# First full version of the DLRM tower in raw Bass: embedding gather, split-float32r bilinear interaction, PSUM-reduced z, three-layer MLP

A Trainium2 kernel in raw Bass, reviewed for correctness before it was run.

## The reference

~~~python
import numpy as np
import jax
import jax.numpy as jnp
def _softmax(x, axis=-1):
    return jax.nn.softmax(x, axis=axis)
def _gelu(x):
    return jax.nn.gelu(x, approximate=True)
def _silu(x):
    return jax.nn.silu(x)
def _sigmoid(x):
    return jax.nn.sigmoid(x)
def _layernorm(x, axis=-1, eps=1e-05):
    m = jnp.mean(x, axis=axis, keepdims=True)
    v = jnp.var(x, axis=axis, keepdims=True)
    return (x - m) / jnp.sqrt(v + eps)
def _scatter_add(tgt, idx, src, axis=0):
    return tgt.at[idx].add(src)
def _segment_sum(src, seg, n):
    return jax.ops.segment_sum(src, seg, n)
kernel_name = 'mk_dlrm_tower_d1_rec_r8_8f5d8a'
def setup_inputs(seed: int=0):
    np.random.seed(seed)
    _w = jnp.asarray
    def _rec_inputs():
        import jax
        import jax.numpy as jnp
        _tk = jax.random.key(seed)
        dense_ctx = jax.random.normal(jax.random.fold_in(_tk, 190), (512, 16), jnp.float32)
        ids = jnp.stack([jax.random.randint(jax.random.fold_in(_tk, 200 + f), (512,), 0, v, jnp.int32) for f, v in enumerate([1000, 1250, 1250, 1250, 125000, 1000, 125000, 125000, 1000, 1250, 1000, 1000, 1000, 1250, 1250, 12500, 1250, 12500, 12500, 1000, 1000, 12500, 1250, 1000, 1250, 1000, 12500, 1000, 1250, 12500, 12500, 1250, 1250, 1000, 1000, 1000, 1250, 1250, 1000, 1250])], axis=1)
        tbl_0 = 0.05 * jax.random.normal(jax.random.fold_in(_tk, 500 + 0), (1000, 64), jnp.float32)
        tbl_1 = 0.05 * jax.random.normal(jax.random.fold_in(_tk, 500 + 1), (1250, 64), jnp.float32)
        tbl_2 = 0.05 * jax.random.normal(jax.random.fold_in(_tk, 500 + 2), (1250, 64), jnp.float32)
        tbl_3 = 0.05 * jax.random.normal(jax.random.fold_in(_tk, 500 + 3), (1250, 64), jnp.float32)
        tbl_4 = 0.05 * jax.random.normal(jax.random.fold_in(_tk, 500 + 4), (125000, 64), jnp.float32)
        tbl_5 = 0.05 * jax.random.normal(jax.random.fold_in(_tk, 500 + 5), (1000, 64), jnp.float32)
        tbl_6 = 0.05 * jax.random.normal(jax.random.fold_in(_tk, 500 + 6), (125000, 64), jnp.float32)
        tbl_7 = 0.05 * jax.random.normal(jax.random.fold_in(_tk, 500 + 7), (125000, 64), jnp.float32)
        tbl_8 = 0.05 * jax.random.normal(jax.random.fold_in(_tk, 500 + 8), (1000, 64), jnp.float32)
        tbl_9 = 0.05 * jax.random.normal(jax.random.fold_in(_tk, 500 + 9), (1250, 64), jnp.float32)
        tbl_10 = 0.05 * jax.random.normal(jax.random.fold_in(_tk, 500 + 10), (1000, 64), jnp.float32)
        tbl_11 = 0.05 * jax.random.normal(jax.random.fold_in(_tk, 500 + 11), (1000, 64), jnp.float32)
        tbl_12 = 0.05 * jax.random.normal(jax.random.fold_in(_tk, 500 + 12), (1000, 64), jnp.float32)
        tbl_13 = 0.05 * jax.random.normal(jax.random.fold_in(_tk, 500 + 13), (1250, 64), jnp.float32)
        tbl_14 = 0.05 * jax.random.normal(jax.random.fold_in(_tk, 500 + 14), (1250, 64), jnp.float32)
        tbl_15 = 0.05 * jax.random.normal(jax.random.fold_in(_tk, 500 + 15), (12500, 64), jnp.float32)
        tbl_16 = 0.05 * jax.random.normal(jax.random.fold_in(_tk, 500 + 16), (1250, 64), jnp.float32)
        tbl_17 = 0.05 * jax.random.normal(jax.random.fold_in(_tk, 500 + 17), (12500, 64), jnp.float32)
        tbl_18 = 0.05 * jax.random.normal(jax.random.fold_in(_tk, 500 + 18), (12500, 64), jnp.float32)
        tbl_19 = 0.05 * jax.random.normal(jax.random.fold_in(_tk, 500 + 19), (1000, 64), jnp.float32)
        tbl_20 = 0.05 * jax.random.normal(jax.random.fold_in(_tk, 500 + 20), (1000, 64), jnp.float32)
        tbl_21 = 0.05 * jax.random.normal(jax.random.fold_in(_tk, 500 + 21), (12500, 64), jnp.float32)
        tbl_22 = 0.05 * jax.random.normal(jax.random.fold_in(_tk, 500 + 22), (1250, 64), jnp.float32)
        tbl_23 = 0.05 * jax.random.normal(jax.random.fold_in(_tk, 500 + 23), (1000, 64), jnp.float32)
        tbl_24 = 0.05 * jax.random.normal(jax.random.fold_in(_tk, 500 + 24), (1250, 64), jnp.float32)
        tbl_25 = 0.05 * jax.random.normal(jax.random.fold_in(_tk, 500 + 25), (1000, 64), jnp.float32)
        tbl_26 = 0.05 * jax.random.normal(jax.random.fold_in(_tk, 500 + 26), (12500, 64), jnp.float32)
        tbl_27 = 0.05 * jax.random.normal(jax.random.fold_in(_tk, 500 + 27), (1000, 64), jnp.float32)
        tbl_28 = 0.05 * jax.random.normal(jax.random.fold_in(_tk, 500 + 28), (1250, 64), jnp.float32)
        tbl_29 = 0.05 * jax.random.normal(jax.random.fold_in(_tk, 500 + 29), (12500, 64), jnp.float32)
        tbl_30 = 0.05 * jax.random.normal(jax.random.fold_in(_tk, 500 + 30), (12500, 64), jnp.float32)
        tbl_31 = 0.05 * jax.random.normal(jax.random.fold_in(_tk, 500 + 31), (1250, 64), jnp.float32)
        tbl_32 = 0.05 * jax.random.normal(jax.random.fold_in(_tk, 500 + 32), (1250, 64), jnp.float32)
        tbl_33 = 0.05 * jax.random.normal(jax.random.fold_in(_tk, 500 + 33), (1000, 64), jnp.float32)
        tbl_34 = 0.05 * jax.random.normal(jax.random.fold_in(_tk, 500 + 34), (1000, 64), jnp.float32)
        tbl_35 = 0.05 * jax.random.normal(jax.random.fold_in(_tk, 500 + 35), (1000, 64), jnp.float32)
        tbl_36 = 0.05 * jax.random.normal(jax.random.fold_in(_tk, 500 + 36), (1250, 64), jnp.float32)
        tbl_37 = 0.05 * jax.random.normal(jax.random.fold_in(_tk, 500 + 37), (1250, 64), jnp.float32)
        tbl_38 = 0.05 * jax.random.normal(jax.random.fold_in(_tk, 500 + 38), (1000, 64), jnp.float32)
        tbl_39 = 0.05 * jax.random.normal(jax.random.fold_in(_tk, 500 + 39), (1250, 64), jnp.float32)
        _rk = jax.random.fold_in(_tk, 7)
        W_top1 = 0.0354441 * jax.random.normal(jax.random.fold_in(_tk, 801), (796, 512), jnp.float32)
        W_top2 = 0.0441942 * jax.random.normal(jax.random.fold_in(_tk, 802), (512, 256), jnp.float32)
        W_top3 = 0.0625 * jax.random.normal(jax.random.fold_in(_tk, 803), (256, 1), jnp.float32)
        b_top1 = jnp.zeros((512,), jnp.float32)
        b_top2 = jnp.zeros((256,), jnp.float32)
        return (dense_ctx, ids, tbl_0, tbl_1, tbl_2, tbl_3, tbl_4, tbl_5, tbl_6, tbl_7, tbl_8, tbl_9, tbl_10, tbl_11, tbl_12, tbl_13, tbl_14, tbl_15, tbl_16, tbl_17, tbl_18, tbl_19, tbl_20, tbl_21, tbl_22, tbl_23, tbl_24, tbl_25, tbl_26, tbl_27, tbl_28, tbl_29, tbl_30, tbl_31, tbl_32, tbl_33, tbl_34, tbl_35, tbl_36, tbl_37, tbl_38, tbl_39, W_top1, b_top1, W_top2, b_top2, W_top3)
    dense_ctx, ids, tbl_0, tbl_1, tbl_2, tbl_3, tbl_4, tbl_5, tbl_6, tbl_7, tbl_8, tbl_9, tbl_10, tbl_11, tbl_12, tbl_13, tbl_14, tbl_15, tbl_16, tbl_17, tbl_18, tbl_19, tbl_20, tbl_21, tbl_22, tbl_23, tbl_24, tbl_25, tbl_26, tbl_27, tbl_28, tbl_29, tbl_30, tbl_31, tbl_32, tbl_33, tbl_34, tbl_35, tbl_36, tbl_37, tbl_38, tbl_39, W_top1, b_top1, W_top2, b_top2, W_top3 = _rec_inputs()
    def _L0_rec_setup():
        import jax, jax.numpy as jnp
        import numpy as np
        B, N, E = (1024, 40, 64)
        P = N * (N - 1) // 2
        def _pair_indices(n):
            row, col = ([], [])
            for i in range(n - 1):
                for j in range(i + 1, n):
                    row.append(i)
                    col.append(j)
            return (np.asarray(row), np.asarray(col))
        key = jax.random.key(seed)
        k1, k2 = jax.random.split(key)
        inputs = jax.random.normal(k1, (B, N, E), dtype=jnp.float32)
        std = float(np.sqrt(2.0 / (E + E)))
        param = jax.random.normal(k2, (E, P, E), dtype=jnp.float32) * std
        return {'inputs': inputs, 'param': param}
    _L0_rec_all = _L0_rec_setup()
    _L0_rec_in = {k: v for k, v in _L0_rec_all.items() if k in ('param',)}
    del _L0_rec_all
    return {'dense_ctx': dense_ctx, 'ids': ids, 'tbl_0': tbl_0, 'tbl_1': tbl_1, 'tbl_2': tbl_2, 'tbl_3': tbl_3, 'tbl_4': tbl_4, 'tbl_5': tbl_5, 'tbl_6': tbl_6, 'tbl_7': tbl_7, 'tbl_8': tbl_8, 'tbl_9': tbl_9, 'tbl_10': tbl_10, 'tbl_11': tbl_11, 'tbl_12': tbl_12, 'tbl_13': tbl_13, 'tbl_14': tbl_14, 'tbl_15': tbl_15, 'tbl_16': tbl_16, 'tbl_17': tbl_17, 'tbl_18': tbl_18, 'tbl_19': tbl_19, 'tbl_20': tbl_20, 'tbl_21': tbl_21, 'tbl_22': tbl_22, 'tbl_23': tbl_23, 'tbl_24': tbl_24, 'tbl_25': tbl_25, 'tbl_26': tbl_26, 'tbl_27': tbl_27, 'tbl_28': tbl_28, 'tbl_29': tbl_29, 'tbl_30': tbl_30, 'tbl_31': tbl_31, 'tbl_32': tbl_32, 'tbl_33': tbl_33, 'tbl_34': tbl_34, 'tbl_35': tbl_35, 'tbl_36': tbl_36, 'tbl_37': tbl_37, 'tbl_38': tbl_38, 'tbl_39': tbl_39, 'W_top1': W_top1, 'b_top1': b_top1, 'W_top2': W_top2, 'b_top2': b_top2, 'W_top3': W_top3, 'L0_rec_param': _L0_rec_in['param']}
def reference(dense_ctx, ids, tbl_0, tbl_1, tbl_2, tbl_3, tbl_4, tbl_5, tbl_6, tbl_7, tbl_8, tbl_9, tbl_10, tbl_11, tbl_12, tbl_13, tbl_14, tbl_15, tbl_16, tbl_17, tbl_18, tbl_19, tbl_20, tbl_21, tbl_22, tbl_23, tbl_24, tbl_25, tbl_26, tbl_27, tbl_28, tbl_29, tbl_30, tbl_31, tbl_32, tbl_33, tbl_34, tbl_35, tbl_36, tbl_37, tbl_38, tbl_39, W_top1, b_top1, W_top2, b_top2, W_top3, L0_rec_param):
    import jax
    import jax.numpy as jnp
    def _L0_rec_ref(inputs, param):
        import jax, jax.numpy as jnp
        import numpy as np
        B, N, E = (1024, 40, 64)
        P = N * (N - 1) // 2
        def _pair_indices(n):
            row, col = ([], [])
            for i in range(n - 1):
                for j in range(i + 1, n):
                    row.append(i)
                    col.append(j)
            return (np.asarray(row), np.asarray(col))
        n = inputs.shape[1]
        rowidx, colidx = _pair_indices(n)
        p = inputs[:, rowidx]
        q = inputs[:, colidx]
        out = jnp.einsum('bie,fie,bif->bi', p, param, q)
        return out[:, None, :]
    e = jnp.stack([tbl_0[ids[:, 0]], tbl_1[ids[:, 1]], tbl_2[ids[:, 2]], tbl_3[ids[:, 3]], tbl_4[ids[:, 4]], tbl_5[ids[:, 5]], tbl_6[ids[:, 6]], tbl_7[ids[:, 7]], tbl_8[ids[:, 8]], tbl_9[ids[:, 9]], tbl_10[ids[:, 10]], tbl_11[ids[:, 11]], tbl_12[ids[:, 12]], tbl_13[ids[:, 13]], tbl_14[ids[:, 14]], tbl_15[ids[:, 15]], tbl_16[ids[:, 16]], tbl_17[ids[:, 17]], tbl_18[ids[:, 18]], tbl_19[ids[:, 19]], tbl_20[ids[:, 20]], tbl_21[ids[:, 21]], tbl_22[ids[:, 22]], tbl_23[ids[:, 23]], tbl_24[ids[:, 24]], tbl_25[ids[:, 25]], tbl_26[ids[:, 26]], tbl_27[ids[:, 27]], tbl_28[ids[:, 28]], tbl_29[ids[:, 29]], tbl_30[ids[:, 30]], tbl_31[ids[:, 31]], tbl_32[ids[:, 32]], tbl_33[ids[:, 33]], tbl_34[ids[:, 34]], tbl_35[ids[:, 35]], tbl_36[ids[:, 36]], tbl_37[ids[:, 37]], tbl_38[ids[:, 38]], tbl_39[ids[:, 39]]], axis=1)
    z = _L0_rec_ref(e, L0_rec_param)
    z = z.reshape(z.shape[0], -1)
    h = jnp.concatenate([z, dense_ctx], axis=1)
    h = jnp.maximum(h @ W_top1 + b_top1, 0.0)
    h = jnp.maximum(h @ W_top2 + b_top2, 0.0)
    y = h @ W_top3
    return y
_drawn_inputs = setup_inputs
def setup_inputs(seed=0):
    import zlib
    import numpy as np
    out = dict(_drawn_inputs(seed))
    spreads = {'b_top1': (0.0, 0.1), 'b_top2': (0.0, 0.1)}
    factors = {}
    for name, (base, spread) in spreads.items():
        noise = np.random.default_rng([zlib.crc32(name.encode()), seed]).standard_normal(out[name].shape)
        drawn = base * np.exp(spread * noise) if base else spread * noise
        out[name] = jnp.asarray(drawn.astype(out[name].dtype))
    for name, factor in factors.items():
        out[name] = (out[name] * factor).astype(out[name].dtype)
    return out
~~~

## The kernel

A first version; none has passed the check yet.

The kernel gathers 40 embedding tables, transposes them in pairs, and forms all 780 bilinear pair terms in 200 steps of two 128-wide tiles. Float32r high and low halves of weights and inputs keep the matmuls close to fp32 accuracy. Each product is summed over its partitions by selector matmuls into 32-row quadrants of one PSUM bank, and that bank is drained as seven z chunks. Rotating buffers and hand-placed semaphores let the five engines overlap, and a split-precision MLP finishes the tower.

~~~python
from contextlib import ExitStack
import concourse.bass as bass
from concourse import mybir
P = 128
BATCH = 512
TABLES = 40
EMB = 64
DENSE = 16
HID1 = 512
HID2 = 256
BLOCKS = TABLES // 2
ROWBLKS = BATCH // P
QUAD = 32
F32 = mybir.dt.float32
F32R = mybir.dt.float32r
I32 = mybir.dt.int32
ALU = mybir.AluOpType
ACT = mybir.ActivationFunctionType
def plan_steps():
    steps, ends = [], []
    for m in range(BLOCKS):
        steps += [("cross", m, j) for j in range(m)]
        if m % 2:
            steps.append(("diag", m - 1, m))
        ends.append(len(steps))
    return steps, ends
def tile_pairs():
    tiles = []
    for kind, m, j in plan_steps()[0]:
        if kind == "cross":
            tiles += [((2 * j, c), (2 * j + 1, c)) for c in (2 * m, 2 * m + 1)]
        else:
            tiles += [((2 * k, 2 * k + 1), None) for k in (m, j)]
    return tiles
STEPS, BLOCK_END = plan_steps()
NSTEPS = len(STEPS)
CHUNK = 5
CHUNKS = NSTEPS // CHUNK
BATCH_STEPS = 2
ZTILES = 2 * P // QUAD * QUAD // 4
ZSTEPS = ZTILES // 2
ZCHUNKS = -(-NSTEPS // ZSTEPS)
DENSE_ROW = 8
def z_row(tile, odd):
    chunk, at = divmod(tile, ZTILES)
    return chunk * P + (at % 4) * QUAD + 2 * (at // 4) + odd
RAW_SLOTS = 2
W_SLOTS = 3
X_SLOTS = 3
V_SLOTS = 3
PROD_SLOTS = 6
ROW_SLOTS = 3
def block_prep_at():
    at = {0: [0, 1]}
    for m in range(1, BLOCKS - 1):
        lead = 0 if m <= 6 else 6
        at.setdefault(BLOCK_END[m] - lead, []).append(m + 1)
    return at
def chunk_prep_at():
    at = {0: [0, 1]}
    for k in range(2, CHUNKS):
        at.setdefault(CHUNK * (k - 2) + 1, []).append(k)
    return at
def dlrm_tower(nc, dense_t, ids, tables, weights, w1, b1, w2, b2, w3, ident_in, out):
    assert NSTEPS % CHUNK == 0 and NSTEPS % BATCH_STEPS == 0
    prep_block, prep_chunk = block_prep_at(), chunk_prep_at()
    K1 = ZCHUNKS
    K2 = HID1 // P
    K3 = HID2 // P
    SPLIT_W1_AT = NSTEPS // 2
    with ExitStack() as ctx:
        def sb(name, shape, dt):
            return ctx.enter_context(nc.sbuf_tensor(name, shape, dt))
        def sem(name):
            return ctx.enter_context(nc.semaphore(name))
        ident = sb("ident", [P, P + 2 * QUAD], F32)
        selector = sb("selector", [P, 2 * QUAD], F32)
        ids_sb = sb("ids_sb", [P, ROWBLKS, TABLES], I32)
        rows = sb("rows", [P, ROW_SLOTS, ROWBLKS, 2, EMB], F32)
        x_t = sb("x_t", [P, BLOCKS, BATCH], F32)
        x_split = sb("x_split", [P, 2, 2, BATCH], F32R)
        x_dup = sb("x_dup", [P, X_SLOTS, 2, 2, BATCH], F32R)
        raw = sb("raw", [P, RAW_SLOTS, CHUNK * P], F32)
        w_high = sb("w_high", [P, 2, CHUNK * P], F32R)
        w_low = sb("w_low", [P, 2, CHUNK * P], F32R)
        w_st = sb("w_st", [P, W_SLOTS, 2, CHUNK * P], F32R)
        prod = sb("prod", [P, PROD_SLOTS, 2, BATCH], F32)
        z_high = sb("z_high", [P, K1, BATCH], F32R)
        z_low = sb("z_low", [P, K1, BATCH], F32R)
        w3_sb = sb("w3_sb", [P, K3], F32)
        b1_sb = sb("b1_sb", [P, K2], F32)
        b2_sb = sb("b2_sb", [P, K3], F32)
        dense_sb = sb("dense_sb", [DENSE, BATCH], F32)
        w1_raw = sb("w1_raw", [P, HID1], F32)
        w1_high = sb("w1_high", [P, K1, HID1], F32R)
        w1_low = sb("w1_low", [P, K1, HID1], F32R)
        w2_raw = sb("w2_raw", [P, HID2], F32)
        w2_high = sb("w2_high", [P, K2, HID2], F32R)
        w2_low = sb("w2_low", [P, K2, HID2], F32R)
        h1 = prod[:, 0:2, :, :].rearrange("p a b n -> p (a b) n")
        h1_high = x_dup[:, 0, :, :, :].rearrange("p a b n -> p (a b) n")
        h1_low = x_dup[:, 1, :, :, :].rearrange("p a b n -> p (a b) n")
        h2 = prod[:, 4, :, :]
        y_sb = prod[0:1, 5, 0, :]
        v_ps = ctx.enter_context(nc.psum_tensor("v_ps", [P, V_SLOTS, 2, BATCH], F32))
        z_ps = ctx.enter_context(nc.psum_tensor("z_ps", [P, BATCH], F32))
        t_ps = ctx.enter_context(nc.psum_tensor("t_ps", [P, BATCH], F32))
        h1_ps = v_ps[:, 0:2, :, :].rearrange("p a b n -> p (a b) n")
        h2_ps = v_ps[:, 2, :, :]
        y_ps = t_ps[0:1, :]
        consts_loaded = sem("consts_loaded")
        ids_loaded = sem("ids_loaded")
        mlp_loaded = sem("mlp_loaded")
        w1_loaded = [sem(f"w1_loaded{i}") for i in range(2)]
        w2_loaded = sem("w2_loaded")
        gathered = [sem(f"gathered{m}") for m in range(BLOCKS)]
        transposed = sem("transposed")
        x_copied = sem("x_copied")
        x_low_done = sem("x_low_done")
        x_dup_moved = [sem(f"x_dup_moved{i}") for i in range(X_SLOTS)]
        raw_loaded = [sem(f"raw_loaded{i}") for i in range(RAW_SLOTS)]
        w_high_done = sem("w_high_done")
        w_st_high = sem("w_st_high")
        w_low_done = sem("w_low_done")
        w_low_moved = [sem(f"w_low_moved{i}") for i in range(W_SLOTS)]
        v_done = sem("v_done")
        prod_done = sem("prod_done")
        reduced = sem("reduced")
        z_high_done = sem("z_high_done")
        z_low_done = sem("z_low_done")
        w1_high_done = sem("w1_high_done")
        w1_low_done = sem("w1_low_done")
        w2_high_done = sem("w2_high_done")
        w2_low_done = sem("w2_low_done")
        h1_summed = sem("h1_summed")
        h1_done = sem("h1_done")
        h1_high_done = sem("h1_high_done")
        h1_low_done = sem("h1_low_done")
        h2_summed = sem("h2_summed")
        h2_done = sem("h2_done")
        y_summed = sem("y_summed")
        y_done = sem("y_done")
        y_stored = sem("y_stored")
        block = ctx.enter_context(nc.Block())
        def selector_at(tile):
            first = QUAD - 1 - 2 * (tile % ZTILES // 4)
            return selector[:, first:first + QUAD]
        def blocks_before(t):
            return sum(len(v) for at, v in prep_block.items() if at <= t)
        @block.sync
        def _(sp):
            sp.dma_start(ids_sb[:, :, :], ids.rearrange("(k p) c -> p k c", p=P)).then_inc(ids_loaded, 16)
            sp.dma_start(ident[:, :], ident_in[:, 0:P + 2 * QUAD]).then_inc(consts_loaded, 16)
            sp.dma_start(selector[:, :], ident_in[:, P + 2 * QUAD:]).then_inc(consts_loaded, 16)
            sp.dma_start(dense_sb[:, :], dense_t).then_inc(consts_loaded, 16)
            def load_raw(k):
                if k >= RAW_SLOTS:
                    sp.wait_ge(w_high_done, k - RAW_SLOTS + 1)
                    sp.wait_ge(w_st_high, 2 * (k - RAW_SLOTS + 1))
                    sp.wait_ge(w_low_done, k - RAW_SLOTS + 1)
                sp.dma_start(raw[:, k % RAW_SLOTS, :], weights[:, k * CHUNK * P:(k + 1) * CHUNK * P]) \
                    .then_inc(raw_loaded[k % RAW_SLOTS], 16)
            def move_low(k):
                sp.wait_ge(w_low_done, k + 1)
                if k >= W_SLOTS:
                    sp.wait_ge(v_done, CHUNK * (k - W_SLOTS + 1))
                sp.dma_start(w_st[EMB:P, k % W_SLOTS, 0, :].bitcast(F32), w_low[0:EMB, k % 2, :].bitcast(F32)) \
                    .then_inc(w_low_moved[k % W_SLOTS], 16)
                sp.dma_start(w_st[0:EMB, k % W_SLOTS, 1, :].bitcast(F32), w_low[EMB:P, k % 2, :].bitcast(F32)) \
                    .then_inc(w_low_moved[k % W_SLOTS], 16)
            def duplicate(m):
                sp.wait_ge(x_copied, 2 * (m + 1))
                sp.wait_ge(x_low_done, m + 1)
                if m >= X_SLOTS:
                    sp.wait_ge(v_done, BLOCK_END[(m - X_SLOTS) | 1])
                for half in range(2):
                    for table in range(2):
                        sp.dma_start(x_dup[half * EMB:(half + 1) * EMB, m % X_SLOTS, table, :, :].bitcast(F32),
                                     x_split[table * EMB:(table + 1) * EMB, m % 2, :, :].bitcast(F32)) \
                            .then_inc(x_dup_moved[m % X_SLOTS], 16)
            for k in range(RAW_SLOTS):
                load_raw(k)
            for t in range(NSTEPS):
                for k in prep_chunk.get(t, []):
                    move_low(k)
                    if k + 1 >= RAW_SLOTS and k + 1 < CHUNKS:
                        load_raw(k + 1)
                for m in prep_block.get(t, []):
                    duplicate(m)
                if t == CHUNK:
                    sp.dma_start(b1_sb[:, :], b1).then_inc(mlp_loaded, 16)
                    sp.dma_start(b2_sb[:, :], b2).then_inc(mlp_loaded, 16)
                    sp.dma_start(w3_sb[:, :], w3).then_inc(mlp_loaded, 16)
                k = t - SPLIT_W1_AT
                if 0 <= k < K1:
                    if k >= 1:
                        sp.wait_ge(w1_high_done, k)
                        sp.wait_ge(w1_low_done, k)
                    sp.dma_start(w1_raw[:, :], w1[k * P:(k + 1) * P, :]).then_inc(w1_loaded[k % 2], 16)
                k -= K1
                if 0 <= k < K2:
                    if k >= 1:
                        sp.wait_ge(w2_high_done, k)
                        sp.wait_ge(w2_low_done, k)
                    sp.dma_start(w2_raw[:, :], w2[k * P:(k + 1) * P, :]).then_inc(w2_loaded, 16)
            sp.wait_ge(y_done, 1)
            sp.dma_start(out, y_sb).then_inc(y_stored, 16)
            sp.wait_ge(y_stored, 16)
        @block.gpsimd
        def _(pool):
            pool.wait_ge(ids_loaded, 16)
            for c in range(TABLES):
                m = c // 2
                if c % 2 == 0 and m >= ROW_SLOTS:
                    pool.wait_ge(transposed, m - ROW_SLOTS + 1)
                for k in range(ROWBLKS):
                    pool.indirect_dma_start(
                        rows[:, m % ROW_SLOTS, k, c % 2, :], None, tables[c],
                        bass.IndirectOffsetOnAxis(ap=ids_sb[:, k, c:c + 1], axis=0),
                    ).then_inc(gathered[m], 16)
            for k in range(K1):
                pool.wait_ge(w1_loaded[k % 2], 16 * (k // 2 + 1))
                pool.wait_ge(w1_high_done, k + 1)
                nc.gpsimd.tensor_tensor(w1_low[:, k, :], w1_raw[:, :], w1_high[:, k, :],
                                        ALU.subtract).then_inc(w1_low_done, 1)
            for k in range(K2):
                pool.wait_ge(w2_high_done, k + 1)
                nc.gpsimd.tensor_tensor(w2_low[:, k, :], w2_raw[:, :], w2_high[:, k, :],
                                        ALU.subtract).then_inc(w2_low_done, 1)
        @block.scalar
        def _(act):
            def split_chunk(k):
                act.wait_ge(raw_loaded[k % RAW_SLOTS], 16 * (k // RAW_SLOTS + 1))
                if k >= 2:
                    act.wait_ge(w_low_done, k - 1)
                nc.scalar.activation(w_high[:, k % 2, :], raw[:, k % RAW_SLOTS, :], ACT.Copy) \
                    .then_inc(w_high_done, 1)
                if k >= W_SLOTS:
                    act.wait_ge(v_done, CHUNK * (k - W_SLOTS + 1))
                for tile in range(2):
                    half = slice(tile * EMB, (tile + 1) * EMB)
                    nc.scalar.activation(w_st[half, k % W_SLOTS, tile, :], raw[half, k % RAW_SLOTS, :],
                                         ACT.Copy).then_inc(w_st_high, 1)
            def copy_block(m):
                act.wait_ge(transposed, m + 1)
                nc.scalar.activation(x_t[:, m, :], t_ps[:, :], ACT.Copy).then_inc(x_copied, 1)
                if m >= 2:
                    act.wait_ge(x_dup_moved[(m - 2) % X_SLOTS], 64 * ((m - 2) // X_SLOTS + 1))
                    act.wait_ge(x_low_done, m - 1)
                nc.scalar.activation(x_split[:, m % 2, 0, :], t_ps[:, :], ACT.Copy).then_inc(x_copied, 1)
            def z_chunk(n):
                act.wait_ge(reduced, min((n + 1) * ZSTEPS, NSTEPS) // BATCH_STEPS)
                nc.scalar.activation(z_high[:, n, :], z_ps[:, :], ACT.Copy).then_inc(z_high_done, 1)
            for t in range(NSTEPS):
                for k in prep_chunk.get(t, []):
                    split_chunk(k)
                for m in prep_block.get(t, []):
                    copy_block(m)
                if t >= ZSTEPS + 6 and (t - 6) % ZSTEPS == 0:
                    z_chunk((t - 6) // ZSTEPS - 1)
                k = t - SPLIT_W1_AT
                if 0 <= k < K1:
                    act.wait_ge(w1_loaded[k % 2], 16 * (k // 2 + 1))
                    nc.scalar.activation(w1_high[:, k, :], w1_raw[:, :], ACT.Copy).then_inc(w1_high_done, 1)
                k -= K1
                if 0 <= k < K2:
                    act.wait_ge(w2_loaded, 16 * (k + 1))
                    nc.scalar.activation(w2_high[:, k, :], w2_raw[:, :], ACT.Copy).then_inc(w2_high_done, 1)
            z_chunk(ZCHUNKS - 1)
            act.wait_ge(mlp_loaded, 48)
            for i in range(K2):
                act.wait_ge(h1_summed, i + 1)
                nc.scalar.activation(h1[:, i, :], h1_ps[:, i, :], ACT.Relu, bias=b1_sb[:, i:i + 1]) \
                    .then_inc(h1_done, 1)
                nc.scalar.activation(h1_high[:, i, :], h1_ps[:, i, :], ACT.Relu, bias=b1_sb[:, i:i + 1]) \
                    .then_inc(h1_high_done, 1)
            for i in range(K3):
                act.wait_ge(h2_summed, i + 1)
                nc.scalar.activation(h2[:, i, :], h2_ps[:, i, :], ACT.Relu, bias=b2_sb[:, i:i + 1]) \
                    .then_inc(h2_done, 1)
            act.wait_ge(y_summed, 1)
            nc.scalar.activation(y_sb, y_ps, ACT.Copy).then_inc(y_done, 1)
        @block.vector
        def _(dve):
            def low_chunk(k):
                dve.wait_ge(w_high_done, k + 1)
                if k >= 2:
                    dve.wait_ge(w_low_moved[(k - 2) % W_SLOTS], 32 * ((k - 2) // W_SLOTS + 1))
                nc.vector.tensor_tensor(w_low[:, k % 2, :], raw[:, k % RAW_SLOTS, :], w_high[:, k % 2, :],
                                        ALU.subtract).then_inc(w_low_done, 1)
            def low_block(m):
                dve.wait_ge(x_copied, 2 * (m + 1))
                if m >= 2:
                    dve.wait_ge(x_dup_moved[(m - 2) % X_SLOTS], 64 * ((m - 2) // X_SLOTS + 1))
                nc.vector.tensor_tensor(x_split[:, m % 2, 1, :], x_t[:, m, :], x_split[:, m % 2, 0, :],
                                        ALU.subtract).then_inc(x_low_done, 1)
            def z_chunk(n):
                dve.wait_ge(z_high_done, n + 1)
                nc.vector.tensor_tensor(z_low[:, n, :], z_ps[:, :], z_high[:, n, :], ALU.subtract) \
                    .then_inc(z_low_done, 1)
            def multiply(t):
                kind, m, j = STEPS[t]
                dve.wait_ge(v_done, t + 1)
                if t >= PROD_SLOTS:
                    dve.wait_ge(reduced, (t - PROD_SLOTS) // BATCH_STEPS + 1)
                if kind == "cross":
                    x = x_t[:, j, :].unsqueeze(1).to_broadcast([P, 2, BATCH])
                else:
                    x = x_t[:, m:m + 2, :]
                nc.vector.tensor_tensor(prod[:, t % PROD_SLOTS, :, :], v_ps[:, t % V_SLOTS, :, :], x,
                                        ALU.mult).then_inc(prod_done, 1)
            for t in range(NSTEPS):
                for k in prep_chunk.get(t, []):
                    low_chunk(k)
                for m in prep_block.get(t, []):
                    low_block(m)
                if t >= ZSTEPS + 6 and (t - 6) % ZSTEPS == 0:
                    z_chunk((t - 6) // ZSTEPS - 1)
                multiply(t)
            z_chunk(ZCHUNKS - 1)
            for i in range(K2):
                dve.wait_ge(h1_done, i + 1)
                dve.wait_ge(h1_high_done, i + 1)
                nc.vector.tensor_tensor(h1_low[:, i, :], h1[:, i, :], h1_high[:, i, :], ALU.subtract) \
                    .then_inc(h1_low_done, 1)
        @block.tensor
        def _(pe):
            def transpose_block(m):
                pe.wait_ge(gathered[m], 16 * 2 * ROWBLKS)
                if m >= 1:
                    pe.wait_ge(x_copied, 2 * m)
                for k in range(ROWBLKS):
                    last = nc.tensor.transpose(
                        t_ps[:, k * P:(k + 1) * P],
                        rows[:, m % ROW_SLOTS, k, :, :].rearrange("p c e -> p (c e)"),
                        ident[:, QUAD:QUAD + P])
                last.then_inc(transposed, 1)
            def bilinear(t):
                kind, m, j = STEPS[t]
                k, at = divmod(t, CHUNK)
                if at == 0:
                    pe.wait_ge(w_st_high, 2 * (k + 1))
                    pe.wait_ge(w_low_moved[k % W_SLOTS], 32 * (k // W_SLOTS + 1))
                newest = max(m, j)
                pe.wait_ge(x_dup_moved[newest % X_SLOTS], 64 * (newest // X_SLOTS + 1))
                if t >= V_SLOTS:
                    pe.wait_ge(prod_done, t - V_SLOTS + 1)
                for tile in range(2):
                    blk, table = (m, tile) if kind == "cross" else ((m, j)[tile], 1)
                    for part in range(2):
                        last = nc.tensor.matmul(
                            v_ps[:, t % V_SLOTS, tile, :],
                            w_st[:, k % W_SLOTS, tile, at * P:(at + 1) * P],
                            x_dup[:, blk % X_SLOTS, table, part, :],
                            start=(part == 0), stop=(part == 1))
                last.then_inc(v_done, 1)
            def reduce_batch(n):
                t0 = n * BATCH_STEPS
                chunk = t0 // ZSTEPS
                pe.wait_ge(prod_done, t0 + BATCH_STEPS)
                if t0 % ZSTEPS == 0 and chunk >= 1:
                    pe.wait_ge(z_high_done, chunk)
                    pe.wait_ge(z_low_done, chunk)
                last_of_chunk = t0 % ZSTEPS == ZSTEPS - BATCH_STEPS or t0 == NSTEPS - BATCH_STEPS
                for i in range(2 * BATCH_STEPS):
                    step, tile = t0 + i // 2, 2 * t0 + i
                    quad = tile % 4
                    ends = last_of_chunk and not (quad == 0 and t0 == NSTEPS - BATCH_STEPS)
                    last = nc.tensor.matmul(z_ps[quad * QUAD:(quad + 1) * QUAD, :], selector_at(tile),
                                            prod[:, step % PROD_SLOTS, i % 2, :],
                                            start=(t0 % ZSTEPS == 0), stop=ends)
                if t0 == NSTEPS - BATCH_STEPS:
                    last = nc.tensor.matmul(z_ps[0:QUAD, :],
                                            ident[0:DENSE, QUAD - DENSE_ROW:2 * QUAD - DENSE_ROW],
                                            dense_sb[:, :], start=False, stop=True)
                last.then_inc(reduced, 1)
            pe.wait_ge(consts_loaded, 48)
            for t in range(NSTEPS):
                for m in prep_block.get(t, []):
                    transpose_block(m)
                bilinear(t)
                if t >= V_SLOTS and (t - V_SLOTS) % BATCH_STEPS == BATCH_STEPS - 1:
                    reduce_batch((t - V_SLOTS) // BATCH_STEPS)
            for n in range((NSTEPS - 1 - V_SLOTS - BATCH_STEPS + 1) // BATCH_STEPS + 1, NSTEPS // BATCH_STEPS):
                reduce_batch(n)
            def layer(out_ps, w_hi, w_lo, in_hi, in_lo, chunks, in_ready, summed):
                for n in range(chunks):
                    if in_ready is not None:
                        in_ready(n)
                    for p, (w, x) in enumerate(((w_hi, in_hi), (w_lo, in_hi), (w_hi, in_lo))):
                        last = nc.tensor.matmul(out_ps, w(n), x(n), start=(n == 0 and p == 0),
                                                stop=(n == chunks - 1 and p == 2))
                last.then_inc(summed, 1)
            pe.wait_ge(prod_done, NSTEPS)
            pe.wait_ge(w1_high_done, K1)
            pe.wait_ge(w1_low_done, K1)
            def z_ready(n):
                pe.wait_ge(z_high_done, n + 1)
                pe.wait_ge(z_low_done, n + 1)
            def h1_ready(n):
                pe.wait_ge(h1_high_done, n + 1)
                pe.wait_ge(h1_low_done, n + 1)
            for i in range(K2):
                cols = slice(i * P, (i + 1) * P)
                layer(h1_ps[:, i, :], lambda n: w1_high[:, n, cols], lambda n: w1_low[:, n, cols],
                      lambda n: z_high[:, n, :], lambda n: z_low[:, n, :], K1, z_ready if i == 0 else None,
                      h1_summed)
            pe.wait_ge(w2_high_done, K2)
            pe.wait_ge(w2_low_done, K2)
            for i in range(K3):
                cols = slice(i * P, (i + 1) * P)
                layer(h2_ps[:, i, :], lambda n: w2_high[:, n, cols], lambda n: w2_low[:, n, cols],
                      lambda n: h1_high[:, n, :], lambda n: h1_low[:, n, :], K2, h1_ready if i == 0 else None,
                      h2_summed)
            pe.wait_ge(mlp_loaded, 48)
            pe.wait_ge(x_copied, 2 * BLOCKS)
            for n in range(K3):
                pe.wait_ge(h2_done, n + 1)
                last = nc.tensor.matmul(y_ps, w3_sb[:, n:n + 1], h2[:, n, :], start=(n == 0),
                                        stop=(n == K3 - 1))
            last.then_inc(y_summed, 1)
def kernel(**inputs):
    import numpy as np
    import concourse.bacc as bacc
    from concourse.bass_utils import run_bass_kernel_spmd
    pair_of = {}
    for r in range(TABLES - 1):
        for c in range(r + 1, TABLES):
            pair_of[(r, c)] = len(pair_of)
    tiles = tile_pairs()
    param = np.asarray(inputs["L0_rec_param"])
    npairs = param.shape[1]
    order = np.array([[npairs if rc is None else pair_of[rc] for rc in t] for t in tiles])
    padded = np.concatenate([param, np.zeros((EMB, 1, EMB), param.dtype)], axis=1)
    weights = padded[:, order.reshape(NSTEPS, 2, 2), :]
    weights = np.ascontiguousarray(weights.transpose(2, 0, 1, 3, 4).reshape(P, NSTEPS * P))
    w_top1 = np.asarray(inputs["W_top1"])
    w1 = np.zeros((ZCHUNKS * P, HID1), w_top1.dtype)
    for t, pairs in enumerate(tiles):
        for odd, rc in enumerate(pairs):
            if rc is not None:
                w1[z_row(t, odd)] = w_top1[pair_of[rc]]
    dense_at = (ZCHUNKS - 1) * P + DENSE_ROW
    w1[dense_at:dense_at + DENSE] = w_top1[npairs:]
    consts = np.zeros((P, P + 4 * QUAD), np.float32)
    consts[:, QUAD:QUAD + P] = np.eye(P, dtype=np.float32)
    consts[0:EMB, P + 2 * QUAD + QUAD - 1] = 1.0
    consts[EMB:P, P + 2 * QUAD + QUAD] = 1.0
    arrays = {
        "dense_t": np.ascontiguousarray(np.asarray(inputs["dense_ctx"]).T),
        "ids": np.ascontiguousarray(inputs["ids"]),
        "weights": weights,
        "w1": w1,
        "b1": np.ascontiguousarray(np.asarray(inputs["b_top1"]).reshape(-1, P).T),
        "w2": np.ascontiguousarray(inputs["W_top2"]),
        "b2": np.ascontiguousarray(np.asarray(inputs["b_top2"]).reshape(-1, P).T),
        "w3": np.ascontiguousarray(np.asarray(inputs["W_top3"]).reshape(-1, P).T),
        "consts": consts,
    }
    for c in range(TABLES):
        arrays[f"tbl_{c}"] = np.ascontiguousarray(inputs[f"tbl_{c}"])
    nc = bacc.Bacc("TRN2", target_bir_lowering=False, num_devices=1)
    dram = {name: nc.dram_tensor(name, a.shape, mybir.dt.from_np(a.dtype), kind="ExternalInput").ap()
            for name, a in arrays.items()}
    y = nc.dram_tensor("y", (1, BATCH), F32, kind="ExternalOutput").ap()
    dlrm_tower(nc, dram["dense_t"], dram["ids"], [dram[f"tbl_{c}"] for c in range(TABLES)], dram["weights"],
               dram["w1"], dram["b1"], dram["w2"], dram["b2"], dram["w3"], dram["consts"], y)
    result = run_bass_kernel_spmd(nc, [arrays], core_ids=[0])
    return result.results[0]["y"].reshape(BATCH, 1)
~~~

## The check

The check is the build for the chip, then a run in the instruction-level simulator with its race detector on. The run must end, and the outputs must be finite and agree with the reference within bounds. The ways it can end:

A. it passes
B. a data race: two accesses to the same memory (SBUF, PSUM or DRAM) that nothing orders, a PSUM bank conflict among them
C. a semaphore race: a wait that different increments can meet, or an increment or clear that is not ordered with a wait and can change what the wait sees
D. deadlock or hang: instructions wait on each other for ever, whether the build finds the cycle, the simulator stops, or the run times out
E. NaN or inf turns up in an output or on the way
F. wrong values: finite, but they differ from the reference by more than the check allows
G. a read of memory that was never written or still holds another tile's data, or an access out of bounds
H. the build refuses the kernel: no space, an operand or instruction that the hardware rules do not allow, or a check of the builder such as low-precision accumulation
I. the chip stops the program with an error

## The review, before the run

**Geometry.** `plan_steps` gives 190 cross and 10 diag steps, so NSTEPS=200, CHUNKS=40, ZSTEPS=32 and ZCHUNKS=7. `v_ps` takes six PSUM banks and `z_ps` and `t_ps` one each, eight in all. SBUF adds up to about 207,500 bytes per partition, under the roughly 208 KiB the Trainium skill (SBUF) gives as usable.

**Layout, safe.** Weight partitions are (tile, f) and columns are (odd, e). `w_st` stacks high over low for tile 0 and low over high for tile 1, and `x_dup` repeats one table on both halves. `selector_at` places its ones at columns 2·idx and 2·idx+1, which matches `z_row`. Dense rows 8..23 of quadrant 0 miss the last chunk's rows 0..7.

**PSUM groups, safe.** `start=(t0 % ZSTEPS == 0)` fires once per quadrant per chunk. The dense matmul joins quadrant 0 with `start=False`.

**Weight path, safe.** `raw`, `w_high`, `w_low` and `w_st` are each rewritten only after their readers' counts. For `w_st`, `v_done >= CHUNK*(k-2)` covers chunk k-3.

**`prod`, `v_ps`, `rows`, `t_ps`, safe.** Their waits are `reduced >= (t-6)//2+1`, `prod_done >= t-2`, `transposed >= m-2` and `x_copied >= 2m`. `gathered[m]` receives 8·16=128, as awaited.

**`x_dup`, doubtful.** `bilinear` waits only for `newest = max(m, j)`. An older even block is normally covered by its own cross steps, but block 0 has none. Step 1, `diag(0,1)`, reads slot 0 after waiting only on `x_dup_moved[1]`. Nothing on the tensor engine has waited for `x_dup_moved[0]`. Both sets of copies go out on the SP queue, block 0 first. The Trainium skill (DMA: Bandwidth & Descriptors) says completion is not FIFO per issuing engine, so this may be an ordering hole. Whether it is reported depends on how the detector treats one queue.

**`z_ps` handover, least trusted.** The tensor engine calls `reduce_batch((t - V_SLOTS) // BATCH_STEPS)` when `(t - V_SLOTS) % BATCH_STEPS == BATCH_STEPS - 1`. With V_SLOTS=3, batch n runs at t=2n+4, after `bilinear(t)`.
- Batch 15 closes chunk 0 at t=34.
- Batch 16 has t0=32 and chunk=1. It runs at t=36 and first waits `z_high_done >= 1` and `z_low_done >= 1`.

ScalarE can deliver its half. Its `z_chunk(0)` at t=38 needs `reduced >= 16`, which holds, and the preparation before it (`split_chunk(9)`, needing `v_done >= 35`) is satisfied.

VectorE runs `z_chunk(0)` at loop position 38, since `t >= ZSTEPS + 6`. That comes after `multiply(36)` and `multiply(37)`.
- `multiply(36)` needs `v_done >= 37` and `reduced >= 16`; both hold.
- `multiply(37)` needs `v_done >= 38`, which only `bilinear(37)` can supply.
- `bilinear(37)` follows batch 16 in the tensor engine's program, and batch 16 waits for `z_low_done`.

The tensor engine therefore holds `v_done` at 37 while waiting for `z_low_done >= 1`. VectorE waits for `v_done >= 38` before it can raise `z_low_done` above 0. No other engine increments either semaphore, so the cycle is closed and does not depend on timing. Draining the chunk on VectorE before `multiply(37)` would break it.

**Before t=36.** Block preparations at t=0, 2, 4, 8, 12, 18, 24, 26 and 34, and chunk preparations at 5k−9, need only progress already made. No earlier stall was found.

**Later code.** The `w1`/`w2` loads start at t=100 and the MLP comes after the loop, so neither is reached. Their waits look balanced. `h1`, `h1_high` and `h2` alias `prod` and `x_dup` after `prod_done >= NSTEPS`.

**Build.** Float32r copies are bitcast to F32 on both sides, so no DMA casts. VectorE takes at most one PSUM input. A float32r producer rule over the DMA-written half of `w_st` is a small risk.

Chances: A 1%, B 27%, C 2%, D 62%, E 1%, F 1%, G 1%, H 4%, I 1%.

Forecast: D

## The result

The version deadlocked.

~~~text
DeadlockException: Deadlock detected!
simulate(): machine quiescent with 24 timeline(s) still parked — deadlock:
  core 0 I-1177: parked on SemWait { wait: SyncWait { sync_type: semaphore, id: 140, ant_name: Some("v_done"), wait_mode: sem_ge_imm, wait_value: Some(40), wait_reg: None }, receive_overhead_ns: 8 }
  core 0 I-1178: parked on DeviceAcquire { device: Engine { engine: Activation, component: WAIT_STAGE }, role: OTHER, parts: DeviceParts { mask: 65535, mode: 0 } }
  core 0 I-1180: parked on DeviceAcquire { device: Engine { engine: Activation, component: WAIT_STAGE }, role: OTHER, parts: DeviceParts { mask: 65535, mode: 0 } }
  core 0 I-1182: parked on DeviceAcquire { device: Engine { engine: Activation, component: WAIT_STAGE }, role: OTHER, parts: DeviceParts { mask: 65535, mode: 0 } }
  core 0 I-1620: parked on SemWait { wait: SyncWait { sync_type: semaphore, id: 140, ant_name: Some("v_done"), wait_mode: sem_ge_imm, wait_value: Some(38), wait_reg: None }, receive_overhead_ns: 11 }
  core 0 I-202: parked on SemWait { wait: SyncWait { sync_type: semaphore, id: 136, ant_name: Some("w_low_done"), wait_mode: sem_ge_imm, wait_value: Some(11), wait_reg: None }, receive_overhead_ns: 0 }
  core 0 I-2634: parked on DeviceAcquire { device: Engine { engine: PE, component: WAIT_STAGE }, role: OTHER, parts: DeviceParts { mask: 65535, mode: 0 } }
  core 0 I-2634: parked on SemWait { wait: SyncWait { sync_type: semaphore, id: 144, ant_name: Some("z_low_done"), wait_mode: sem_ge_imm, wait_value: Some(1), wait_reg: None }, receive_overhead_ns: 29 }
  core 0 I-2635: parked on DeviceAcquire { device: Engine { engine: PE, component: WAIT_STAGE }, role: OTHER, parts: DeviceParts { mask: 65535, mode: 0 } }
  core 0 I-2636: parked on DeviceAcquire { device: Engine { engine: PE, component: WAIT_STAGE }, role: OTHER, parts: DeviceParts { mask: 65535, mode: 0 } }
  core 0 I-2637: parked on DeviceAcquire { device: Engine { engine: PE, component: WAIT_STAGE }, role: OTHER, parts: DeviceParts { mask: 65535, mode: 0 } }
  core 0 I-2639: parked on DeviceAcquire { device: Engine { engine: PE, component: WAIT_STAGE }, role: OTHER, parts: DeviceParts { mask: 65535, mode: 0 } }
  core 0 I-866: parked on SemWait { wait: SyncWait { sync_type: semaphore, id: 126, ant_name: Some("transposed"), wait_mode: sem_ge_imm, wait_value: Some(11), wait_reg: None }, receive_overhead_ns: 8 }
  Core 0: DVE waits for PE, PE waits for DVE.
[cut]
~~~

## The repair

A later version passed the same check. Against the failing version:

~~~diff
--- before.py
+++ after.py
@@ -208,6 +208,16 @@
             sp.wait_ge(y_stored, 16)
         @block.gpsimd
         def _(pool):
+            def split_mlp_weights():
+                for k in range(K1):
+                    pool.wait_ge(w1_loaded[k % 2], 16 * (k // 2 + 1))
+                    pool.wait_ge(w1_high_done, k + 1)
+                    nc.gpsimd.tensor_tensor(w1_low[:, k, :], w1_raw[:, :], w1_high[:, k, :],
+                                            ALU.subtract).then_inc(w1_low_done, 1)
+                for k in range(K2):
+                    pool.wait_ge(w2_high_done, k + 1)
+                    nc.gpsimd.tensor_tensor(w2_low[:, k, :], w2_raw[:, :], w2_high[:, k, :],
+                                            ALU.subtract).then_inc(w2_low_done, 1)
             pool.wait_ge(ids_loaded, 16)
             for c in range(TABLES):
                 m = c // 2
@@ -218,15 +228,8 @@
                         rows[:, m % ROW_SLOTS, k, c % 2, :], None, tables[c],
                         bass.IndirectOffsetOnAxis(ap=ids_sb[:, k, c:c + 1], axis=0),
                     ).then_inc(gathered[m], 16)
-            for k in range(K1):
-                pool.wait_ge(w1_loaded[k % 2], 16 * (k // 2 + 1))
-                pool.wait_ge(w1_high_done, k + 1)
-                nc.gpsimd.tensor_tensor(w1_low[:, k, :], w1_raw[:, :], w1_high[:, k, :],
-                                        ALU.subtract).then_inc(w1_low_done, 1)
-            for k in range(K2):
-                pool.wait_ge(w2_high_done, k + 1)
-                nc.gpsimd.tensor_tensor(w2_low[:, k, :], w2_raw[:, :], w2_high[:, k, :],
-                                        ALU.subtract).then_inc(w2_low_done, 1)
+                if c == TABLES - 5:
+                    split_mlp_weights()
         @block.scalar
         def _(act):
             def split_chunk(k):
@@ -256,8 +259,8 @@
                     split_chunk(k)
                 for m in prep_block.get(t, []):
                     copy_block(m)
-                if t >= ZSTEPS + 6 and (t - 6) % ZSTEPS == 0:
-                    z_chunk((t - 6) // ZSTEPS - 1)
+                if t >= ZSTEPS + 4 and (t - 4) % ZSTEPS == 0:
+                    z_chunk((t - 4) // ZSTEPS - 1)
                 k = t - SPLIT_W1_AT
                 if 0 <= k < K1:
                     act.wait_ge(w1_loaded[k % 2], 16 * (k // 2 + 1))
@@ -314,8 +317,8 @@
                     low_chunk(k)
                 for m in prep_block.get(t, []):
                     low_block(m)
-                if t >= ZSTEPS + 6 and (t - 6) % ZSTEPS == 0:
-                    z_chunk((t - 6) // ZSTEPS - 1)
+                if t >= ZSTEPS + 4 and (t - 4) % ZSTEPS == 0:
+                    z_chunk((t - 4) // ZSTEPS - 1)
                 multiply(t)
             z_chunk(ZCHUNKS - 1)
             for i in range(K2):
~~~

## Which parts matter

Each of these was run through the same check:

- only the part of the repair at lines 211 to 211 (from `pool.wait_ge(ids_loaded, 16)`) of the failing version: deadlocked, as before
- only the part of the repair at lines 259 to 260 (from `if t >= ZSTEPS + 6 and (t - 6) % ZSTEPS == 0:`) of the failing version: deadlocked, as before
- only the part of the repair at lines 317 to 318 (from `if t >= ZSTEPS + 6 and (t - 6) % ZSTEPS == 0:`) of the failing version: deadlocked, as before
- the repair without its part at lines 221 to 229 (from `for k in range(K1):`) of the failing version: deadlocked, as before
- the repair without its part at lines 259 to 260 (from `if t >= ZSTEPS + 6 and (t - 6) % ZSTEPS == 0:`) of the failing version: deadlocked, as before
- the repair without its part at lines 317 to 318 (from `if t >= ZSTEPS + 6 and (t - 6) % ZSTEPS == 0:`) of the failing version: deadlocked, as before

## Why

**The fault.** The printed cycle is between the tensor engine and VectorE, over when a z chunk is drained. ZSTEPS is 32, BATCH_STEPS is 2 and V_SLOTS is 3, so reduce batch n is issued at t=2n+4, after `bilinear(t)`. Batch 16 opens chunk 1 at t=36 and waits `pe.wait_ge(z_low_done, chunk)` with chunk=1.

On VectorE, `z_chunk(0)` stands at t=38, because of `if t >= ZSTEPS + 6 and (t - 6) % ZSTEPS == 0`. It comes after `multiply(37)`, which waits `dve.wait_ge(v_done, t + 1)`, that is 38. The 38th increment comes from `bilinear(37)`, which follows batch 16 in the tensor engine's code. Each engine waits for an increment that lies behind the other's wait.

The message matches:
- `z_low_done` at 1 is parked on PE, and `v_done` at 38 is the wait of `multiply(37)`.
- `v_done` at 40 is ScalarE in `split_chunk(10)` at t=41, so it had already passed its `z_chunk(0)` at t=38.
- `w_low_done` at 11 is the sync engine's `move_low(10)`.
- `transposed` at 11 is the gather of block 13.

The last three are victims.

**Changing 6 to 4 on VectorE (lines 317-318).** `z_chunk(0)` now stands at t=36, before `multiply(36)`. The latest tensor-engine increments it needs, directly or through ScalarE, are `v_done` of 36 and `reduced` of 16, and both are issued before batch 16. The same holds for every later chunk. Without this part the repair deadlocks.

**Changing 6 to 4 on ScalarE (lines 259-260).** This is needed too, by a second cycle counted from the code; the output of that run is not printed. Take VectorE at 4 and ScalarE at 6, chunk 2:
- VectorE at t=100 waits for `z_high_done` of 3.
- ScalarE raises that at t=102, after its t=101 activation of `w1_high`, which waits for the second `w1_raw` load.
- The sync engine issues that load at t=101, after `move_low(22)`, which waits for `w_low_done` of 23.
- VectorE supplies that in `low_chunk(22)` at t=101, behind its own wait.

**Moving the weight splits on GpSimd (lines 221-229).** This removes a third cycle, again counted from the code. In the failing version the `w1_low` loop follows all gathers.
- The gather of block 19 waits for `transposed` of 17, which is block 16's transpose, at t=122.
- The sync engine at t=101 waits for `w1_low_done` of 1 before the next `w1_raw` load, and ScalarE at t=101 waits for that load.
- VectorE at t=106 then waits in `low_chunk(23)` for `w_high_done` of 24.
- `prod_done` stays at 106, and `bilinear(109)` needs 107, so t=122 is never reached.

With `if c == TABLES - 5`, the split follows block 17's gathers. They need `transposed` of 15, which is block 14's transpose at t=92. The repair without this part deadlocks.

The part at line 211 only defines the function; alone it is never called, and that run deadlocked.

**Cure.** All three changes alter instruction order so that each awaited increment can be issued. No wait is deleted, so this cures the fault and does not merely silence the check.

**Not settled.** No tool output is shown for the runs of parts, so the second and third cycles rest on counting. An offset of 5 on both engines would also put `z_chunk(0)` before `multiply(37)`; not run.

## On a chip

The kernel would hang on a chip as well, since the semaphore order comes from the code and no timing can break it. The Trainium skill (Debugging Trainium Hangs) lists an unsatisfiable set of semaphore waits as a cause of hangs and describes the execute timing out; no chip run is shown.

## The review in hindsight

The letter and the printed cycle were right. The deciding step was placing batch 16 after `bilinear(36)` on the tensor engine and `z_chunk(0)` after `multiply(37)` on VectorE. The wait values it gave, `v_done` 38 and `z_low_done` 1, are the ones in the message.

The real flaw concerns the code after t=100. That it is not reached was right, but "Their waits look balanced" is as far as the review went there. Matching counts do not show that the waits can be met in program order. The GpSimd loop for `w1_low` stands after all the gathers, and the last of those waits for `transposed` of 17, at t=122, while the sync engine needs `w1_low_done` at t=101. Setting those two positions side by side would have shown another cycle.

"Draining the chunk on VectorE before `multiply(37)` would break it" holds for that one cycle only: the run with just that part still deadlocked.

The `x_dup` doubt, at 27% for B, concerned a line the repair leaves alone. The repaired version passed, so the check does not report it; whether a chip orders those two copies is not shown.

## What to carry to other kernels

When one accumulator is drained by other engines between groups, write down the loop position of the producer's wait and of the drain on each engine, and check that nothing ahead of the drain needs work behind that wait. Balanced counts are not enough: each awaited increment must be reachable in its own engine's program order. After finding one deadlock, trace past it; here three separate reorderings were needed, and every run that left one out still deadlocked.
